# A change to a kernel

A Trainium2 kernel in raw Bass. Each change is traced through the code before it is run; then its result is given, and at the end why.

## The inputs

From the reference program:

~~~python
kernel_name = 'mk_cond_seq_d2_seqx_r8_be7c54'
~~~

The reference program's inputs, by name, type and shape:

~~~text
x: float32 [4, 256, 128]
cond_1024: float32 [4, 128]
L0_cond_norm1_w: float32 [128]
L0_cond_film1_w: float32 [128, 256]
L0_cond_film1_b: float32 [256]
L0_cond_q_w: float32 [128, 128]
L0_cond_q_b: float32 [128]
L0_cond_k_w: float32 [128, 128]
L0_cond_k_b: float32 [128]
L0_cond_v_w: float32 [128, 128]
L0_cond_v_b: float32 [128]
L0_cond_proj_w: float32 [128, 128]
L0_cond_proj_b: float32 [128]
L0_cond_norm2_w: float32 [128]
L0_cond_film2_w: float32 [128, 256]
L0_cond_film2_b: float32 [256]
L0_cond_mlp_w1: float32 [128, 512]
L0_cond_mlp_b1: float32 [512]
L0_cond_mlp_w2: float32 [512, 128]
L0_cond_mlp_b2: float32 [128]
L1_cond_W_ada: float32 [128, 128]
L1_cond_b_ada: float32 [128]
L1_cond_ln1_g: float32 [128]
L1_cond_ln1_b: float32 [128]
L1_cond_Wqkv: float32 [3072, 128]
L1_cond_qn_g: float32 [64]
L1_cond_qn_b: float32 [64]
L1_cond_kn_g: float32 [64]
L1_cond_kn_b: float32 [64]
L1_cond_Wout: float32 [128, 1024]
L1_cond_mlp_g: float32 [128]
L1_cond_mlp_b: float32 [128]
L1_cond_Wgate: float32 [8, 128]
L1_cond_fc1s: float32 [8, 512, 128]
L1_cond_b1s: float32 [8, 512]
L1_cond_fc2s: float32 [8, 128, 512]
L1_cond_b2s: float32 [8, 128]
~~~

## The kernel

This version passes the check below. Parts that the changes do not touch are left out, as marked.

~~~python
import concourse.bass as bass
from concourse import mybir
from contextlib import ExitStack
B, N, D = 4, 256, 128
TOK = B * N
P = 128
NT = TOK // P
TB = N // P
FF = 4 * D
FC = FF // P
H, HD = 16, 64
NP = H // 2
UP = 2 * B
E, DD = 8, 512
EC = DD // P
CAP = TOK // E
GR = P // E
VD = HD + 1
EPS0, EPS1 = 1e-6, 1e-5
SCALE0 = float(D) ** -0.5
COLS = {}
for _name, _n in (("norm1_w", 1), ("film1_b", 2), ("q_b", 1), ("k_b", 1), ("v_b", 1), ("norm2_w", 1),
                  ("film2_b", 2), ("mlp_b1", FC), ("b_ada", 1), ("ln1_g", 1), ("ln1_b", 1), ("qn_g", 1),
                  ("qn_b", 1), ("kn_g", 1), ("kn_b", 1), ("mlp_g", 1), ("mlp_b", 1), ("b1s", E * EC)):
    COLS[_name] = sum(n for _, n in COLS.values()), _n
NCOL = sum(n for _, n in COLS.values())
SHIFTS = [28] + list(range(24, -1, -4))
NR = len(SHIFTS)
CONST32 = {"ident": (0, P), "iota": (P, P), "step": (2 * P, NR)}
NCONST = 2 * P + NR
STAGES = 30
MEAN_WAVE, CENTRE_WAVE, HIGH_WAVE, LOW_WAVE = 9, 10, 18, 22
WAVES = STAGES + (1 + UP) // 2 + 1
NORM_SLOTS = [(2 * b + 2, 1, b) for b in range(B)]
SUM_SLOTS = [(2 * b + 3, 1, b) for b in range(B)]
TURN_SLOTS = [(2 * b + 5, 1, b) for b in range(B - 1)] + [(3, 0, B - 1)]
WOUT_PARTS = {3: [(0, 0), (0, 1)], 9: [(1, 5), (1, 6)], **{s: [(1, s - 4), (0, s - 2)] for s in range(4, 9)}}
HALVES = ((0, 0), (0, 1), (1, 0))
def in_range(p, dp):
    return not isinstance(p, int) or 0 <= p + dp < NP
def has_unit(p, s):
    return not isinstance(p, int) or 0 <= UP * p + s < UP * NP
def qkv_bank(p, t):
    return 3 if isinstance(p, int) and p == 0 and t % 2 == 0 else 4
def wait(eng, semaphore, value):
    if not isinstance(value, int) or value > 0:
        eng.wait_ge(semaphore, value)
def run_layers(eng, stages, once, slot_):
    for w in range(WAVES):
        for k, work in reversed(stages):
            if 0 <= w - k < B:
                work(w - k)
        if w in once:
            once[w]()
        for s in range(2, 2 + UP):
            if w == STAGES + (s - 1) // 2:
                slot_(-1, s)
    with eng.Fori(0, NP - 2) as p:
        for s in range(2, 2 + UP):
            slot_(p, s)
    for p in range(NP - 2, NP):
        for s in range(2, 2 + UP):
            slot_(p, s)
def conditioned_sequence_kernel(nc, x, cols, cond, film1_w, film2_w, wqkvp0, w_ada, mlp_w1, mlp_w2, rows,
                                wqkv, wout, wgate, fc1, fc2, b2s, const32, consti, constm, out):
    f32, bf16, f16, i32 = mybir.dt.float32, mybir.dt.bfloat16, mybir.dt.float16, mybir.dt.int32
    ALU, ACT, AX = mybir.AluOpType, mybir.ActivationFunctionType, mybir.AxisListType
    ds = bass.ds
    ctx = ExitStack()
    with ctx:
        def sb(name, shape, dt=f32):
            return ctx.enter_context(nc.sbuf_tensor(name, shape, dt))
        def sem(name):
            return ctx.enter_context(nc.semaphore(name))
        PS = ctx.enter_context(nc.psum_tensor("banks", [P, 8, 512], f32))
# ... lines 76 to 97 left out
        ident = c32[:, 0:P]
        mhalf = sb("mhalf", [P, 2 * 4])
        def col(name, i=0):
            o = COLS[name][0] + i
            return cols_sb[:, o:o + 1]
# ... lines 103 to 132 left out
        OH = reuse_b[:, :].bitcast(bf16).rearrange("p (t e c) -> p t e c", t=NT, e=E)
        def part(i):
            return reuse_c[:, i * TOK:(i + 1) * TOK]
        def rows_of(ap):
            return ap.rearrange("p (t d) -> p t d", d=D)
# ... lines 138 to 146 left out
        qk_raw = sb("qk_raw", [P, NT, 2 * P])
        qk_sq = sb("qk_sq", [P, TB, 2 * P])
        qk_ss = sb("qk_ss", [P, 8])
        qk_var = sb("qk_var", [P, 8])
        qk_rs = sb("qk_rs", [P, 8])
# ... lines 152 to 191 left out
        mhalf_rdy, xpb_rdy, x1b_rdy, ones_rdy, wsum_rdy, wc_rdy, w16_rdy, h16_rdy = (
            sem(n) for n in ("mhalf_rdy", "xpb_rdy", "x1b_rdy", "ones_rdy", "wsum_rdy", "wc_rdy", "w16_rdy",
                             "h16_rdy"))
        ph_rdy, v_copied = sem("ph_rdy"), sem("v_copied")
# ... lines 196 to 202 left out
        qkv_mm, qkv_copied, sq_rdy, qkss_rdy, var_rdy, rs1_rdy, qkn_rdy, qkt_mm, qk_rdy = (
            sem(n) for n in ("qkv_mm", "qkv_copied", "sq_rdy", "qkss_rdy", "var_rdy", "rs1_rdy", "qkn_rdy",
                             "qkt_mm", "qk_rdy"))
# ... lines 206 to 220 left out
        def tiles(t, b):
            return t[:, b * TB:(b + 1) * TB, :]
# ... lines 223 to 226 left out
        def _(sp):
            xv = x.rearrange("(t p) d -> p t d", p=P)
            for b in range(B):
                sp.dma_start(tiles(x0, b), tiles(xv, b)).then_inc(x_in[b], 16)
            sp.dma_start(w0[:, :, :], wqkvp0).then_inc(l0_in, 16)
            sp.dma_start(rows_sb[:, :, :], rows).then_inc(l0_in, 16)
            sp.dma_start(w1_sb[:, :], mlp_w1).then_inc(mlp_in, 16)
            sp.dma_start(w2_sb[:, :, :], mlp_w2).then_inc(mlp_in, 16)
            sp.dma_start(wqkv_sb[:, :, :, :], wqkv).then_inc(qkvw_in, 16)
            sp.dma_start(wout_sb[:, :, :], wout).then_inc(out_in, 16)
            sp.dma_start(wgate_sb[:, :], wgate).then_inc(out_in, 16)
            sp.dma_start(ci[:, :], consti).then_inc(out_in, 16)
            sp.dma_start(cm[:, :, :], constm).then_inc(out_in, 16)
            sp.dma_start(b2_sb[:, :, :], b2s).then_inc(fc_in, 16)
            sp.dma_start(fc2_sb[:, :, :, :], fc2).then_inc(fc_in, 16)
            sp.wait_ge(w16_rdy, 2)
            sp.dma_start(fc1_sb[:, :, :], fc1).then_inc(fc_in, 16)
            ov = out.rearrange("(t p) d -> p t d", p=P)
            for i in range(2):
                sp.wait_ge(out_rdy, i + 1)
                sp.dma_start(ov[:, 4 * i:4 * i + 4, :], y_out[:, 4 * i:4 * i + 4, :]).then_inc(out_st, 16)
            sp.wait_ge(out_st, 32)
        @block.gpsimd
        def _(pool):
            steps = [0]
            def rstd(dst, tmp, src, scale, eps, done):
                n = src.shape[1]
                nc.gpsimd.tensor_scalar(tmp, src, scale, eps, ALU.mult, ALU.add).then_inc(pool_step, 1)
                steps[0] += 1
                pool.wait_ge(pool_step, steps[0])
                nc.gpsimd.tensor_tensor(dst, tmp, mhalf[:, 0:n], ALU.pow).then_inc(done, 1)
            nc.gpsimd.memset(mhalf[:, :], -0.5).then_inc(mhalf_rdy, 1)
            nc.gpsimd.memset(vv[:, 0, :, :, HD:VD], 1.0).then_inc(ones_rdy, 1)
            nc.gpsimd.memset(vv[:, 1, :, :, HD:VD], 0.0).then_inc(ones_rdy, 1)
            nc.gpsimd.memset(zero[:, :], 0.0).then_inc(ones_rdy, 1)
            pool.wait_ge(mhalf_rdy, 1)
            def norm0(b):
                pool.wait_ge(ss_rdy[0], b + 1)
                sl = slice(b * TB, (b + 1) * TB)
                rstd(rs[0][:, sl], var[0][:, sl], ss[0][:, sl], 1.0 / D, EPS0, rs_rdy[0])
            def add_proj_b(b):
                pool.wait_ge(l0_in, 32)
                pool.wait_ge(x_in[b], 16)
                nc.gpsimd.tensor_tensor(tiles(xpb, b), tiles(x0, b),
                                        rows_sb[:, 0:1, :].broadcast_to([P, TB, D]), ALU.add).then_inc(xpb_rdy, 1)
            def centre_weights():
                pool.wait_ge(wsum_rdy, 1)
                nc.gpsimd.tensor_tensor(wqkv_sb[:, :, 0:2, :].rearrange("p a g (h c) -> p a (g h) c", c=HD),
                                        wqkv_sb[:, :, 0:2, :].rearrange("p a g (h c) -> p a (g h) c", c=HD),
                                        wmean[:, :, :].unsqueeze(3).broadcast_to([P, NP, 4, HD]),
                                        ALU.add).then_inc(wc_rdy, 1)
            def norm1(b):
                sl = slice(b * TB, (b + 1) * TB)
                pool.wait_ge(ss_rdy[1], b + 1)
                rstd(rs[1][:, sl], var[1][:, sl], ss[1][:, sl], 1.0 / D, EPS0, rs_rdy[1])
            def add_mlp_b2(b):
                pool.wait_ge(x1_rdy, b + 1)
                nc.gpsimd.tensor_tensor(tiles(x1b, b), tiles(x1, b),
                                        rows_sb[:, 1:2, :].broadcast_to([P, TB, D]), ALU.add).then_inc(x1b_rdy, 1)
            def norm2(b):
                sl = slice(b * TB, (b + 1) * TB)
                pool.wait_ge(ss_rdy[2], b + 1)
                rstd(rs[2][:, sl], var[2][:, sl], mv[:, 0, sl, 1], 1.0, EPS1, rs_rdy[2])
            def slot_(p, s):
                for s0, dp, b in NORM_SLOTS:
                    if s != s0 or not in_range(p, dp):
                        continue
                    g = 4 * p + 4 * dp + b
                    raw = qk_raw[:, b * TB:(b + 1) * TB, :]
                    first = isinstance(p, int) and p < 0
                    if not first:
                        pool.wait_ge(qkv_copied, 2 * g + 2)
                        nc.gpsimd.tensor_tensor(qk_sq[:, :, :], raw, raw, ALU.mult).then_inc(sq_rdy, 1)
                    pool.wait_ge(var_rdy, g + 1)
                    nc.gpsimd.tensor_tensor(qk_rs[:, :], qk_var[:, :], mhalf[:, :], ALU.pow).then_inc(rs1_rdy, 1)
                    if first:
                        continue
                    pool.wait_ge(rs1_rdy, g + 1)
                    nc.gpsimd.tensor_tensor(
                        raw.rearrange("p t (h c) -> p (t h) c", c=HD),
                        raw.rearrange("p t (h c) -> p (t h) c", c=HD),
                        qk_rs[:, :].unsqueeze(2).broadcast_to([P, 4 * TB, HD]), ALU.mult).then_inc(qkn_rdy, 1)
            run_layers(pool, ((1, norm0), (5, add_proj_b), (17, norm1), (20, add_mlp_b2), (25, norm2)),
                       {CENTRE_WAVE: centre_weights}, slot_)
            pool.wait_ge(ss_rdy[3], 1)
            rstd(rs[3][:, :], var[3][:, :], mv[:, 1, :, 1], 1.0, EPS1, rs_rdy[3])
            pool.wait_ge(xn3_rdy, 1)
            nc.gpsimd.tensor_copy(xh[:, 0, :, :], xn[1][:, :, :]).then_inc(xh_rdy, 1)
            pool.wait_ge(xh_rdy, 1)
            nc.gpsimd.tensor_tensor(xh[:, 1, :, :], xn[1][:, :, :], xh[:, 0, :, :],
                                    ALU.subtract).then_inc(xh_rdy, 1)
        def wout_product(pe, mm, i, a):
            for t in range(4 * i, 4 * i + 4):
                pe.wait_ge(ot_rdy, 4 * a + t // TB + 1)
                last = mm(PS[:, 4 + i, (t % 4) * P:(t % 4 + 1) * P], oT[:, a, t * P:(t + 1) * P],
                          wout_sb[:, a, :], start=(a == 0 and t % 4 == 0), stop=(a == NP - 1),
                          skip_group_check=True)
            return last
        def experts_pe(pe, mm, tr):
            for i in range(2):
                wout_product(pe, mm, i, NP - 1).then_inc(wo_mm, 1)
            for i in range(2):
# ... lines 329 to 357 left out
            for t in range(NT):
                pe.wait_ge(oh_rdy, t + 1)
                for i in range(2):
                    for j in range(2):
                        last = mm(PS[:, i, :], xh[:, j, t, :], OH[:, t, 4 * i:4 * i + 4, :],
                                  start=(t == 0 and j == 0), stop=(t == NT - 1 and j == 1))
                    if t == NT - 1:
                        last.then_inc(gath_mm, 1)
# ... lines 366 to 411 left out
        def _(pe):
# ... lines 413 to 421 left out
            def transposes(i, src, bank0, b):
                pe.wait_ge(xn_rdy[i], b + 1)
                for t in range(TB):
                    last = tr(PS[:, bank0 + b, t * P:(t + 1) * P], src[:, b * TB + t, :], ident)
                last.then_inc(t_done[i], 1)
            def ada():
                pe.wait_ge(silu_rdy, 1)
                pe.wait_ge(film_rdy, 1)
                mm(PS[:, 7, 0:B], wada_sb[:, :], silu[:, 3, :], start=True, stop=True).then_inc(ada_mm, 1)
            def qkv0(b):
                pe.wait_ge(l0_in, 32)
                pe.wait_ge(h_rdy[0], b + 1)
                if b == B - 1:
                    pe.wait_ge(film_rdy, 2)
                h = hT[0][:, b * N:(b + 1) * N]
                mm(PS[:, 4 + b, 0:N], w0[:, 0, :], h, start=True, stop=True)
                mm(PS[:, 4 + b, N:2 * N], w0[:, 1, :], h, start=True, stop=True)
                for t in range(TB):
                    last = mm(PS[:, b, t * P:(t + 1) * P], h[:, t * P:(t + 1) * P], w0[:, 2, :],
                              start=True, stop=True)
                last.then_inc(qkv0_mm, 1)
            def scores0(b):
                pe.wait_ge(qk0_rdy, b + 1)
                for t in range(TB):
                    last = mm(PS[:, 4 + b, t * N:(t + 1) * N], qT0[:, b * N + t * P:b * N + (t + 1) * P],
                              kT0[:, b * N:(b + 1) * N], start=True, stop=True)
                last.then_inc(s0_mm, 1)
            def turn_probs0(b):
                pe.wait_ge(pn0_rdy, b + 1)
                pe.wait_ge(v0_rdy, b + 1)
                for m in range(TB):
                    for t in range(TB):
                        last = tr(PS[:, b, m * N + t * P:m * N + (t + 1) * P], pn0[:, b, t, m * P:(m + 1) * P],
                                  ident)
                last.then_inc(pt0_mm, 1)
            def values0(b):
                pe.wait_ge(pt0_rdy, b + 1)
                for m in range(TB):
                    last = mm(PS[:, 4 + b, 0:N], v0[:, b * TB + m, :], pT0[:, b, m, :],
                              start=(m == 0), stop=(m == TB - 1))
                last.then_inc(o0_mm, 1)
            def project0(b):
                pe.wait_ge(o0_rdy, b + 1)
                for t in range(TB):
                    last = mm(PS[:, b, t * P:(t + 1) * P], oT0[:, b * N + t * P:b * N + (t + 1) * P], w0[:, 3, :],
                              start=True, stop=True)
                last.then_inc(proj_mm, 1)
            def mlp_up(b):
                pe.wait_ge(mlp_in, 32)
                pe.wait_ge(h_rdy[1], b + 1)
                for c in range(FC):
                    last = mm(PS[:, b + 4 * (c // 2), (c % 2) * N:(c % 2 + 1) * N], w1_sb[:, c * P:(c + 1) * P],
                              hT[1][:, b * N:(b + 1) * N], start=True, stop=True)
                    if c % 2:
                        last.then_inc(up_mm, 1)
            def mlp_down(b):
                pe.wait_ge(gel_rdy, b + 1)
                for t in range(TB):
                    for c in range(FC):
                        last = mm(PS[:, b, t * P:(t + 1) * P],
                                  gel[:, c, b * N + t * P:b * N + (t + 1) * P], w2_sb[:, c, :],
                                  start=(c == 0), stop=(c == FC - 1))
                last.then_inc(down_mm, 1)
            def scores(p, s, b, hh):
                u = UP * p + s
                pe.wait_ge(qk_rdy, 4 * (p + s // UP) + b + 1)
                wait(pe, exp_rdy, u - 1)
                hs = slice(hh * HD, (hh + 1) * HD)
                for t in range(TB):
                    last = mm(PS[:, s % 2, t * N:(t + 1) * N], qT[hs, b, t * P:(t + 1) * P], kT[hs, b, :],
                              start=True, stop=True)
                last.then_inc(s_mm, 1)
            def one(p):
                return slice(p, p + 1) if isinstance(p, int) else ds(p, 1)
            def make_qkv(p, t):
                g = NT * p + t
                nt, np_ = (t + 1) % NT, p + (t + 1) // NT
                first = isinstance(p, int) and p <= 0
                if first:
                    wait(pe, v_copied, g - 1)
                    if g >= 1:
                        pe.wait_ge(qkv_copied, g)
                    if np_ == 0:
                        pe.wait_ge(h16_rdy, 2 * (nt // TB) + 2)
                else:
                    wait(pe, v_copied, g)
                bank = qkv_bank(p, t)
                if in_range(np_, 0):
                    for n, (i, j) in enumerate(HALVES):
                        last = mm(PS[:, bank, 0:2 * P], h16[:, i, nt * P:(nt + 1) * P],
                                  wqkv16[:, j, one(np_), 0:2 * P], start=(n == 0), stop=(n == 2))
                if in_range(p, 0):
                    for n, (i, j) in enumerate(HALVES):
                        last = mm(PS[:, bank, 2 * P:3 * P], h16[:, i, t * P:(t + 1) * P],
                                  wqkv16[:, j, one(p), 2 * P:3 * P], start=(n == 0), stop=(n == 2))
                last.then_inc(qkv_mm, 1)
            def turn_probs(p, s):
                u = UP * p + s
                pe.wait_ge(exp_rdy, u + 1)
                wait(pe, pt_rdy, u - 1)
                for m in range(TB):
                    for t in range(TB):
                        last = tr(PS[:, 2 + s % 2, m * N + t * P:m * N + (t + 1) * P],
                                  pr[:, s % 2, t, m * P:(m + 1) * P], ident)
                last.then_inc(pt_mm, 1)
            def turn_qk(p, b):
                g = 4 * p + b
                pe.wait_ge(qkn_rdy, g + 1)
                wait(pe, qk_rdy, g)
                for i in range(2):
                    for t in range(TB):
                        last = tr(PS[:, 5, i * N + t * P:i * N + (t + 1) * P], qk_raw[:, b * TB + t, i * P:(i + 1) * P],
                                  ident)
                last.then_inc(qkt_mm, 1)
            def values(p, s):
                u, b, hh = UP * p + s, (s % UP) // 2, s % 2
                pe.wait_ge(pt_rdy, u + 1)
                wait(pe, o_rdy, u)
                for t in range(TB):
                    for m in range(TB):
                        for n, (i, j) in enumerate(HALVES):
                            last = mm(PS[:, 6, t * VD:(t + 1) * VD], pT[:, s % 2, i, m, t * P:(t + 1) * P],
                                      vv[:, j, b * TB + m, hh, :], start=(m == 0 and n == 0),
                                      stop=(m == TB - 1 and n == 2))
                last.then_inc(pv_mm, 1)
            def turn_out(p, b):
                g = 4 * p + b
                pe.wait_ge(o_rdy, 2 * g + 2)
                if isinstance(p, int):
                    wait(pe, ot_rdy, g)
                for t in range(TB):
                    last = tr(PS[:, 7, t * P:(t + 1) * P], on[:, b * TB + t, :], ident)
                last.then_inc(ot_mm, 1)
            def first_qk():
                pe.wait_ge(w16_rdy, 2)
                pe.wait_ge(x2_rdy, B)
                make_qkv(-1, NT - 1)
            def slot_(p, s):
                if has_unit(p, s + 1):
                    scores(p, s + 1, (s + 1) % UP // 2, (s + 1) % 2)
                if has_unit(p, s):
                    if isinstance(p, int) and p < 0:
                        pe.wait_ge(ones_rdy, 3)
                        if s == 1 + UP:
                            pe.wait_ge(v_copied, NT - 1)
                    turn_probs(p, s)
                for s0, dp, b in TURN_SLOTS:
                    if s == s0 and in_range(p, dp):
                        turn_qk(p + dp, b)
                if s in (3, 5, 7, 9) and in_range(p, 0):
                    turn_out(p, (s - 3) // 2)
                if has_unit(p, s - 1):
                    values(p, s - 1)
                if in_range(p, 1):
                    make_qkv(p + 1, s - 2)
                elif s > 2:
                    pe.wait_ge(out_in, 64)
                    pe.wait_ge(v_copied, NT * NP)
                    if s > 3:
                        pe.wait_ge(qk_rdy, 4 * NP)
                    for i, a in WOUT_PARTS[s]:
                        wout_product(pe, mm, i, a)
            run_layers(pe, ((3, lambda b: transposes(0, xn[0], 0, b)), (5, qkv0), (7, scores0), (11, turn_probs0),
                            (13, values0), (15, project0), (19, lambda b: transposes(1, xn[1], 4, b)),
                            (21, mlp_up), (23, mlp_down), (27, lambda b: transposes(2, xn[0], 4, b))),
                       {4: ada, STAGES - 1: first_qk}, slot_)
            experts_pe(pe, mm, tr)
        @block.scalar
        def _(act):
            av = nc.scalar.activation
            act.dma_start(cols_sb[:, :], cols).then_inc(film_in, 16)
            act.dma_start(cond_sb[:, :], cond).then_inc(film_in, 16)
            act.dma_start(film_w[0][:, :], film1_w).then_inc(film_in, 16)
            act.dma_start(film_w[1][:, :], film2_w).then_inc(film_in, 16)
            act.dma_start(c32[:, :], const32).then_inc(const_in, 16)
            act.dma_start(wada_sb[:, :], w_ada).then_inc(const_in, 16)
            act.wait_ge(film_in, 64)
            av(silu[:, 0, :], cond_sb[:, :], ACT.Exp, scale=-1.0).then_inc(silu_exp, 1)
            def turned(i, bank0, scale, bias, b):
                act.wait_ge(t_done[i], b + 1)
                av(hT[i][:, b * N:(b + 1) * N], PS[:, bank0 + b, 0:N], ACT.Identity, scale=scale,
                   bias=bias).then_inc(h_rdy[i], 1)
            def film0(b):
                act.wait_ge(film_rdy, 1)
                turned(0, 0, fA[0][:, b:b + 1], fB[0][:, b:b + 1], b)
            def film1(b):
                turned(1, 4, fA[1][:, b:b + 1], fB[1][:, b:b + 1], b)
            def affine1(b):
                act.wait_ge(film_rdy, 3)
                turned(2, 4, col("ln1_g"), fB[2][:, b:b + 1], b)
            def bias_qk0(b):
                act.wait_ge(qkv0_mm, b + 1)
                av(qT0[:, b * N:(b + 1) * N], PS[:, 4 + b, 0:N], ACT.Identity, scale=SCALE0, bias=qbs[:, :])
                av(kT0[:, b * N:(b + 1) * N], PS[:, 4 + b, N:2 * N], ACT.Identity,
                   bias=col("k_b")).then_inc(qk0_rdy, 1)
            def exps0(b):
                act.wait_ge(nm0_rdy, b + 1)
                for t in range(TB):
                    last = av(p0[:, b, t, :], PS[:, 4 + b, t * N:(t + 1) * N], ACT.Exp, bias=nm0[:, b, t:t + 1],
                              accum_out=sum0[:, b, t:t + 1])
                last.then_inc(exp0_rdy, 1)
            def bias_v0(b):
                act.wait_ge(o0_mm, b + 1)
                av(oT0[:, b * N:(b + 1) * N], PS[:, 4 + b, 0:N], ACT.Identity, bias=col("v_b")).then_inc(o0_rdy, 1)
            def high_weights():
                act.wait_ge(wc_rdy, 1)
                av(w_half[0], w_all, ACT.Copy).then_inc(w16_rdy, 1)
            def gelu0(b):
                for c in range(FC):
                    if c % 2 == 0:
                        act.wait_ge(up_mm, 2 * b + c // 2 + 1)
                    last = av(gel[:, c, b * N:(b + 1) * N], PS[:, b + 4 * (c // 2), (c % 2) * N:(c % 2 + 1) * N],
                              ACT.Gelu, bias=col("mlp_b1", c))
                last.then_inc(gel_rdy, 1)
            def copy_qkv(p, t):
                g = NT * p + t
                act.wait_ge(qkv_mm, g + 2)
                nt, np_ = (t + 1) % NT, p + (t + 1) // NT
                bank = qkv_bank(p, t)
                if in_range(np_, 0):
                    last = av(qk_raw[:, nt, :], PS[:, bank, 0:2 * P], ACT.Copy)
                if not in_range(p, 0):
                    last.then_inc(qkv_copied, 1)
                    return
                av(vv[:, 0, t, :, 0:HD], PS[:, bank, 2 * P:3 * P].rearrange("p (h c) -> p h c", c=HD),
                   ACT.Copy).then_inc(qkv_copied, 1)
            def exps(p, s):
                u = UP * p + s
                act.wait_ge(nm_rdy, u + 1)
                wait(act, pt_mm, u - 1)
                for t in range(TB):
                    last = av(pr[:, s % 2, t, :], PS[:, s % 2, t * N:(t + 1) * N], ACT.Exp,
                              bias=nm[:, s % 2, t:t + 1])
                last.then_inc(exp_rdy, 1)
            def norm_qk(p, b):
                g = 4 * p + b
                act.wait_ge(qkt_mm, g + 1)
                av(qT[:, b, :], PS[:, 5, 0:N], ACT.Identity, scale=qg8[:, 0:1], bias=qg8[:, 1:2])
                av(kT[:, b, :], PS[:, 5, N:2 * N], ACT.Identity, scale=col("kn_g"),
                   bias=col("kn_b")).then_inc(qk_rdy, 1)
            def copy_out(p, b):
                g = 4 * p + b
                act.wait_ge(ot_mm, g + 1)
                pp = slice(p, p + 1) if isinstance(p, int) else ds(p, 1)
                av(oT[:, pp, b * N:(b + 1) * N], PS[:, 7, 0:N], ACT.Copy).then_inc(ot_rdy, 1)
            def copy_high(p, s):
                u = UP * p + s
                act.wait_ge(pt_mm, u + 1)
                wait(act, pv_mm, u - 1)
                av(pT[:, s % 2, 0, :, :], PS[:, 2 + s % 2, :].rearrange("p (m n) -> p m n", n=N),
                   ACT.Copy).then_inc(ph_rdy, 1)
            def slot_(p, s):
                if has_unit(p, s):
                    copy_high(p, s)
                if has_unit(p, s + 1):
                    exps(p, s + 1)
                if in_range(p, 1):
                    copy_qkv(p + 1, s - 2)
                for s0, dp, b in TURN_SLOTS:
                    if s == s0 and in_range(p, dp):
                        norm_qk(p + dp, b)
                if s in (3, 5, 7, 9) and in_range(p, 0):
                    copy_out(p, (s - 3) // 2)
            run_layers(act, ((4, film0), (6, bias_qk0), (9, exps0), (14, bias_v0), (20, film1), (22, gelu0),
                             (28, affine1)),
                       {HIGH_WAVE: high_weights, STAGES - 1: lambda: copy_qkv(-1, NT - 1)}, slot_)
            for i in range(2):
                act.wait_ge(x3t_mm, i + 1)
                av(x3T[:, 512 * i:512 * (i + 1)], PS[:, 2 + i, :], ACT.Copy).then_inc(x3t_rdy, 1)
            act.wait_ge(lsub_rdy, 1)
            av(lexp[:, :, :], lsub[:, :, :], ACT.Exp).then_inc(lexp_rdy, 1)
            for i in range(2):
                act.wait_ge(gt_mm, i + 1)
                av(V[:, 512 * i:512 * (i + 1)], PS[:, 5 + i, :], ACT.Copy).then_inc(v_rdy, 1)
            act.wait_ge(nmr_rdy, 1)
            for t in range(NT):
                last = av(xn[1][:, t, :], x3[:, t, :], ACT.Identity, scale=rs[3][:, t:t + 1], bias=nmr[:, t:t + 1])
            last.then_inc(xn3_rdy, 1)
            def copy_slots(t):
                act.wait_ge(oht_mm, t + 1)
                av(ohT[:, :, t * P:(t + 1) * P], PS[:, 2 + t % 4, :].bitcast(bf16).rearrange(
                    "p (e n) -> p e n", e=E), ACT.Copy).then_inc(oht_rdy, 1)
            for t in range(NT - 1):
                copy_slots(t)
            for i in range(2):
                act.wait_ge(gath_mm, i + 1)
                av(gT[:, 4 * i:4 * i + 4, :], PS[:, i, :].rearrange("p (e c) -> p e c", c=CAP), ACT.Identity,
                   scale=col("mlp_g"), bias=col("mlp_b")).then_inc(g_rdy, 1)
            copy_slots(NT - 1)
            for e in range(E):
# ... lines 712 to 714 left out
                for c in range(EC):
                    last = av(hid[:, e % 2, c, :], PS[:, e % 2, c * CAP:(c + 1) * CAP], ACT.Gelu_apprx_tanh,
                              bias=col("b1s", e * EC + c))
                last.then_inc(hid_rdy, 1)
        @block.vector
        def _(dve):
            ts, tt, stt = nc.vector.tensor_scalar, nc.vector.tensor_tensor, nc.vector.scalar_tensor_tensor
            red, cp = nc.vector.tensor_reduce, nc.vector.tensor_copy
            steps = [0]
            def link(ins):
                ins.then_inc(dve_step, 1)
                steps[0] += 1
                dve.wait_ge(dve_step, steps[0])
            def row_stats(i, src, n):
                link(nc.vector.bn_stats(stats[:, i, n, :], src[:, n, :]))
                return nc.vector.bn_aggr(mv[:, i, n, :], stats[:, i, n, :])
            def squares(i, src, b):
                for t in range(TB):
                    n = b * TB + t
                    if n >= 2 or i:
                        dve.wait_ge(dve_step, steps[0])
                    last = nc.vector.tensor_tensor_reduce(out=sq[:, t, :], in0=src[:, n, :], in1=src[:, n, :],
                                                          scale=1.0, scalar=0.0, op0=ALU.mult, op1=ALU.add,
                                                          accum_out=ss[i][:, n:n + 1])
                last.then_inc(ss_rdy[i], 1)
            def scaled(i, src, dst, b):
                dve.wait_ge(rs_rdy[i], b + 1)
                for t in range(TB):
                    n = b * TB + t
                    last = ts(dst[:, n, :], src[:, n, :], rs[i][:, n:n + 1], None, ALU.mult)
                last.then_inc(xn_rdy[i], 1)
            def squares0(b):
                dve.wait_ge(x_in[b], 16)
                if b:
                    dve.wait_ge(ss_rdy[0], b)
                squares(0, x0, b)
            def film():
                dve.wait_ge(silu_exp, 1)
                link(ts(silu[:, 1, :], silu[:, 0, :], 1.0, None, ALU.add))
                link(nc.vector.reciprocal(silu[:, 2, :], silu[:, 1, :]))
                tt(silu[:, 3, :], cond_sb[:, :], silu[:, 2, :], ALU.mult).then_inc(silu_rdy, 1)
                ts(film1c[:, 0:1], col("film1_b", 0), 1.0, None, ALU.add)
                ts(film1c[:, 1:2], col("film2_b", 0), 1.0, None, ALU.add)
# ... lines 758 to 764 left out
                last.then_inc(film_rdy, 1)
            def shift1():
                dve.wait_ge(ada_mm, 1)
                ts(fB[2][:, :], PS[:, 7, 0:B], col("b_ada"), col("ln1_b"), ALU.add, ALU.add).then_inc(film_rdy, 1)
                ts(qg8[:, 0:1], col("qn_g"), HD ** -0.5, None, ALU.mult)
                ts(qg8[:, 1:2], col("qn_b"), HD ** -0.5, None, ALU.mult).then_inc(film_rdy, 1)
            def copy_v0(b):
                dve.wait_ge(qkv0_mm, b + 1)
                cp(tiles(v0, b), PS[:, b, 0:N].rearrange("p (t d) -> p t d", d=D)).then_inc(v0_rdy, 1)
            def row_max0(b):
                dve.wait_ge(s0_mm, b + 1)
                red(nm0[:, b, :], PS[:, 4 + b, :].rearrange("p (t m) -> p t m", m=N), AX.X, ALU.max,
                    negate=True).then_inc(nm0_rdy, 1)
            def normalize0(b):
                dve.wait_ge(exp0_rdy, b + 1)
                link(nc.vector.reciprocal(rec0[:, b, :], sum0[:, b, :]))
                for t in range(TB):
                    last = ts(pn0[:, b, t, :], p0[:, b, t, :], rec0[:, b, t:t + 1], None, ALU.mult)
                last.then_inc(pn0_rdy, 1)
            def copy_probs0(b):
                dve.wait_ge(pt0_mm, b + 1)
                cp(pT0[:, b, :, :], PS[:, b, :].rearrange("p (t m) -> p t m", m=N)).then_inc(pt0_rdy, 1)
            def mean_weights():
                dve.wait_ge(qkvw_in, 16)
                link(red(wsum[:, :, :], wqkv_sb[:, :, 0:2, :].rearrange("p a g (h c) -> p a (g h) c", c=HD), AX.X,
                         ALU.add))
                ts(wmean[:, :, :], wsum[:, :, :], -1.0 / HD, None, ALU.mult).then_inc(wsum_rdy, 1)
            def low_weights():
                dve.wait_ge(w16_rdy, 1)
                tt(w_half[1], w_all, w_half[0], ALU.subtract).then_inc(w16_rdy, 1)
            def residual1(b):
                dve.wait_ge(proj_mm, b + 1)
                dve.wait_ge(xpb_rdy, b + 1)
                tt(tiles(x1, b), PS[:, b, 0:N].rearrange("p (t d) -> p t d", d=D), tiles(xpb, b),
                   ALU.add).then_inc(x1_rdy, 1)
                dve.wait_ge(x1_rdy, b + 1)
                if b:
                    dve.wait_ge(ss_rdy[1], b)
                else:
                    dve.wait_ge(ss_rdy[0], B)
                squares(1, x1, b)
            def residual2(b):
                dve.wait_ge(down_mm, b + 1)
                dve.wait_ge(x1b_rdy, b + 1)
                tt(tiles(x2, b), PS[:, b, 0:N].rearrange("p (t d) -> p t d", d=D), tiles(x1b, b),
                   ALU.add).then_inc(x2_rdy, 1)
                dve.wait_ge(x2_rdy, b + 1)
                for t in range(TB):
                    last = row_stats(0, x2, b * TB + t)
                last.then_inc(ss_rdy[2], 1)
            def normed2(b):
                dve.wait_ge(rs_rdy[2], b + 1)
                dve.wait_ge(t_done[0], b + 1)
                for t in range(TB):
                    n = b * TB + t
                    last = ts(xn[0][:, n, :], x2[:, n, :], mv[:, 0, n, 0:1], rs[2][:, n:n + 1], ALU.subtract,
                              ALU.mult)
                last.then_inc(xn_rdy[2], 1)
            def halve_input(b):
                dve.wait_ge(h_rdy[2], b + 1)
                h = hT[2][:, b * N:(b + 1) * N]
                cp(h16[:, 0, b * N:(b + 1) * N], h).then_inc(h16_rdy, 1)
                dve.wait_ge(h16_rdy, 2 * b + 1)
                tt(h16[:, 1, b * N:(b + 1) * N], h, h16[:, 0, b * N:(b + 1) * N], ALU.subtract).then_inc(h16_rdy, 1)
            def row_max(p, s):
                u = UP * p + s
                dve.wait_ge(s_mm, u + 1)
                wait(dve, exp_rdy, u - 1)
                red(nm[:, s % 2, :], PS[:, s % 2, :].rearrange("p (t m) -> p t m", m=N), AX.X, ALU.max,
                    negate=True).then_inc(nm_rdy, 1)
            def copy_low(p, s):
                u = UP * p + s
                dve.wait_ge(ph_rdy, u + 1)
                tt(pT[:, s % 2, 1, :, :], PS[:, 2 + s % 2, :].rearrange("p (m n) -> p m n", n=N),
                   pT[:, s % 2, 0, :, :], ALU.subtract).then_inc(pt_rdy, 1)
            def copy_v_low(p, t):
                g = NT * p + t
                dve.wait_ge(qkv_copied, g + 2)
                tt(vv[:, 1, t, :, 0:HD], PS[:, qkv_bank(p, t), 2 * P:3 * P].rearrange("p (h c) -> p h c", c=HD),
                   vv[:, 0, t, :, 0:HD], ALU.subtract).then_inc(v_copied, 1)
            def scale_qk(b):
                dve.wait_ge(rs1_rdy, b + 1)
                raw = qk_raw[:, b * TB:(b + 1) * TB, :].rearrange("p t (h c) -> p (t h) c", c=HD)
                tt(raw, raw, qk_rs[:, :].unsqueeze(2).broadcast_to([P, 4 * TB, HD]), ALU.mult).then_inc(qkn_rdy, 1)
            def sum_squares(p, b, first):
                g = 4 * p + b
                raw = qk_raw[:, b * TB:(b + 1) * TB, :]
                if first:
                    dve.wait_ge(qkv_copied, 2 * g + 2)
                    wait(dve, var_rdy, g)
                    tt(qk_sq[:, :, :], raw, raw, ALU.mult).then_inc(sq_rdy, 1)
                dve.wait_ge(sq_rdy, g + 1)
                red(qk_ss[:, :], qk_sq[:, :, :].rearrange("p t (h c) -> p (t h) c", c=HD), AX.X,
                    ALU.add).then_inc(qkss_rdy, 1)
                dve.wait_ge(qkss_rdy, g + 1)
                wait(dve, rs1_rdy, g)
                ts(qk_var[:, :], qk_ss[:, :], 1.0 / HD, EPS1, ALU.mult, ALU.add).then_inc(var_rdy, 1)
            def normalize(p, s):
                u, b, hh = UP * p + s, (s % UP) // 2, s % 2
                dve.wait_ge(pv_mm, u + 1)
                o = PS[:, 6, 0:TB * VD].rearrange("p (t c) -> p t c", c=VD)
                nc.vector.reciprocal(rec[:, s % 2, :], o[:, :, HD]).then_inc(rec_rdy, 1)
                dve.wait_ge(rec_rdy, u + 1)
                tt(on[:, b * TB:(b + 1) * TB, hh * HD:(hh + 1) * HD], o[:, :, 0:HD],
                   rec[:, s % 2, :].unsqueeze(2).broadcast_to([P, TB, HD]), ALU.mult).then_inc(o_rdy, 1)
            def slot_(p, s):
                if has_unit(p, s + 1):
                    row_max(p, s + 1)
                first = isinstance(p, int) and p < 0
                for s0, dp, b in SUM_SLOTS:
                    if s == s0 and in_range(p, dp):
                        if first and b:
                            scale_qk(b - 1)
                        sum_squares(p + dp, b, first)
                if has_unit(p, s - 1):
                    normalize(p, s - 1)
                if has_unit(p, s):
                    copy_low(p, s)
                if in_range(p, 1):
                    copy_v_low(p + 1, s - 2)
                if first and s == 1 + UP:
                    scale_qk(B - 1)
            run_layers(dve, ((0, squares0), (2, lambda b: scaled(0, x0, xn[0], b)), (6, copy_v0), (8, row_max0),
                             (10, normalize0), (12, copy_probs0), (16, residual1),
                             (18, lambda b: scaled(1, x1, xn[1], b)), (24, residual2), (26, normed2),
                             (29, halve_input)),
                       {3: film, 5: shift1, MEAN_WAVE: mean_weights, LOW_WAVE: low_weights}, slot_)
            for i in range(2):
                dve.wait_ge(wo_mm, i + 1)
                tt(x3[:, 4 * i:4 * i + 4, :], PS[:, 4 + i, :].rearrange("p (t d) -> p t d", d=D),
                   x2[:, 4 * i:4 * i + 4, :], ALU.add).then_inc(x3_rdy, 1)
            dve.wait_ge(x3_rdy, 2)
            for t in range(NT):
                last = row_stats(1, x3, t)
            last.then_inc(ss_rdy[3], 1)
            dve.wait_ge(lg_mm, 1)
            lg = PS[:, 0, 0:NT * E].rearrange("p (t e) -> p t e", e=E)
            link(red(lmax[:, :], lg, AX.X, ALU.max))
            tt(lsub[:, :, :], lg, lmax[:, :].unsqueeze(2).broadcast_to([P, NT, E]), ALU.subtract).then_inc(lsub_rdy, 1)
            dve.wait_ge(lexp_rdy, 1)
            link(red(lsum[:, :], lexp[:, :, :], AX.X, ALU.add))
            link(nc.vector.reciprocal(lrec[:, :], lsum[:, :]))
            link(tt(gate[:, :, :].rearrange("p e t -> p t e"), lexp[:, :, :],
                    lrec[:, :].unsqueeze(2).broadcast_to([P, NT, E]), ALU.mult))
            cp(gx[:, :, :, :], gate[:, :, :].rearrange("p e t -> p t e").unsqueeze(3).broadcast_to([P, NT, E, GR]))\
                .then_inc(gx_rdy, 1)
            cp(gx2[:, :, :, :], gate[:, :, :].unsqueeze(3).broadcast_to([P, E, NT, 2])).then_inc(gx_rdy, 1)
            cp(g3[:, :, :, 0], gate[:, :, :]).then_inc(g3_rdy, 1)
            dve.wait_ge(g3_rdy, 1)
            link(tt(gr[:, 0, :, :], gate[:, :, :], g3[:, :, :, 0], ALU.subtract))
            cp(g3[:, :, :, 1], gr[:, 0, :, :]).then_inc(g3_rdy, 1)
            dve.wait_ge(g3_rdy, 2)
            link(tt(gr[:, 1, :, :], gr[:, 0, :, :], g3[:, :, :, 1], ALU.subtract))
            cp(g3[:, :, :, 2], gr[:, 1, :, :]).then_inc(g3_rdy, 1)
            cp(iotab[:, :], c32[:, P:2 * P]).then_inc(constb_rdy, 1)
# ... lines 920 to 922 left out
            dve.wait_ge(rs_rdy[3], 1)
            stt(nmr[:, :], mv[:, 1, :, 0], -1.0, rs[3][:, :], ALU.mult, ALU.mult).then_inc(nmr_rdy, 1)
            dve.wait_ge(gt_mm, 3)
            link(cp(V2[:, :], PS[:, 7, 0:P]))
# ... lines 927 to 930 left out
            with dve.Fori(0, NR) as r:
# ... lines 932 to 935 left out
                ts(okb[:, :], cnt[:, 0:1], float(CAP), None, ALU.is_ge).then_inc(ok_rdy, 1)
                tt(prefix[:, :], prefix[:, :], digit[:, :], ALU.bitwise_or).then_inc(prefix_rdy, 1)
                dve.wait_ge(prefix_rdy, r + 1)
                tt(trial[:, :], prefix[:, :], ci[:, ds(r + 1, 1)], ALU.bitwise_or).then_inc(trial_rdy, 1)
                dve.wait_ge(k_mm, r + 1)
                ts(digit[:, :], PS[:, 4, 0:1], -1.0, c32[:, ds(r + 2 * P, 1)], ALU.add, ALU.mult)\
                    .then_inc(dig_rdy, 1)
                dve.wait_ge(dig_rdy, r + 1)
                dve.wait_ge(trial_rdy, r + 1)
                tt(thr[:, :], trial[:, :], digit[:, :], ALU.bitwise_or).then_inc(thr_rdy, 1)
            dve.wait_ge(thr_rdy, NR + 1)
            kth = thr[:, :].bitcast(f32)
# ... lines 948 to 957 left out
            dve.wait_ge(off_mm, 1)
            stt(slot[:, :], scan2[:, :], PS[:, 6, 0:1], mask[:, :], ALU.add, ALU.mult).then_inc(slot_rdy, 1)
            dve.wait_ge(slot_mm, 1)
            link(cp(slotT[:, :, :, :], PS[:, 7, 0:P].rearrange("p (e t j) -> p e t j", t=NT, j=2)))
# ... lines 962 to 969 left out
            tt(b2_sb[:, :, :], b2_sb[:, :, :], wsel[:, :].unsqueeze(2).broadcast_to([P, E, D]),
               ALU.mult).then_inc(b2w_rdy, 1)
            dve.wait_ge(b2w_rdy, 1)
            for f in range(E):
# ... lines 974 to 980 left out
                link(cp(y2[:, f % 2, 0, :], y))
                tt(y2[:, f % 2, 1, :], y, y2[:, f % 2, 0, :], ALU.subtract).then_inc(y_rdy, 1)
            for i in range(2):
                dve.wait_ge(sum_mm, i + 1)
                tt(y_out[:, 4 * i:4 * i + 4, :], PS[:, 6 + i, :].rearrange("p (t d) -> p t d", d=D),
                   x3[:, 4 * i:4 * i + 4, :], ALU.add).then_inc(out_rdy, 1)
def kernel(**inputs):
# ... lines 988 to 995 left out
    for n in ("qn_g", "qn_b", "kn_g", "kn_b"):
        columns[n] = np.tile(g1(n), 2)
# ... lines 998 to 1004 left out
    tile_of, first = part % GR // 2, (part % 2 == 0)[:, None]
# ... lines 1006 to 1020 left out
    args = [nc.dram_tensor(k, v.shape, mybir.dt.from_np(v.dtype), kind="ExternalInput").ap()
            for k, v in arrays.items()]
    args.append(nc.dram_tensor("out_0", (TOK, D), mybir.dt.float32, kind="ExternalOutput").ap())
# ... lines 1024 to 1027 left out
~~~

## The check

Each version is built for the chip and then run in the instruction-level simulator with its race detector on. The run must end, and the outputs must be finite and agree with the reference within bounds. A version can fail by a data race, a semaphore race, a deadlock, NaN or inf, wrong values, a read of memory that it has not written, or a refusal by the build. The simulator fills memory that was never written with NaN and refuses most reads of bytes that still belong to an earlier tile.

## Change 1, to the kernel above

~~~diff
--- before.py
+++ after.py
@@ -30,7 +30,7 @@
 NCONST = 2 * P + NR
 STAGES = 30
 MEAN_WAVE, CENTRE_WAVE, HIGH_WAVE, LOW_WAVE = 9, 10, 18, 22
-WAVES = STAGES + (1 + UP) // 2 + 1
+WAVES = STAGES + UP
 NORM_SLOTS = [(2 * b + 2, 1, b) for b in range(B)]
 SUM_SLOTS = [(2 * b + 3, 1, b) for b in range(B)]
 TURN_SLOTS = [(2 * b + 5, 1, b) for b in range(B - 1)] + [(3, 0, B - 1)]
@@ -45,16 +45,15 @@
 def wait(eng, semaphore, value):
     if not isinstance(value, int) or value > 0:
         eng.wait_ge(semaphore, value)
-def run_layers(eng, stages, once, slot_):
+def run_layers(eng, stages, once, first_slot, slot_):
     for w in range(WAVES):
         for k, work in reversed(stages):
             if 0 <= w - k < B:
                 work(w - k)
         if w in once:
             once[w]()
-        for s in range(2, 2 + UP):
-            if w == STAGES + (s - 1) // 2:
-                slot_(-1, s)
+        if w >= STAGES:
+            first_slot(w - STAGES + 2)
     with eng.Fori(0, NP - 2) as p:
         for s in range(2, 2 + UP):
             slot_(p, s)
@@ -287,27 +286,30 @@
                 sl = slice(b * TB, (b + 1) * TB)
                 pool.wait_ge(ss_rdy[2], b + 1)
                 rstd(rs[2][:, sl], var[2][:, sl], mv[:, 0, sl, 1], 1.0, EPS1, rs_rdy[2])
+            def first_slot(s):
+                b = s - 2
+                if b < B:
+                    pool.wait_ge(var_rdy, b + 1)
+                    if b:
+                        pool.wait_ge(qkn_rdy, b)
+                    nc.gpsimd.tensor_tensor(qk_rs[:, :], qk_var[:, :], mhalf[:, :], ALU.pow).then_inc(rs1_rdy, 1)
             def slot_(p, s):
                 for s0, dp, b in NORM_SLOTS:
                     if s != s0 or not in_range(p, dp):
                         continue
                     g = 4 * p + 4 * dp + b
                     raw = qk_raw[:, b * TB:(b + 1) * TB, :]
-                    first = isinstance(p, int) and p < 0
-                    if not first:
-                        pool.wait_ge(qkv_copied, 2 * g + 2)
-                        nc.gpsimd.tensor_tensor(qk_sq[:, :, :], raw, raw, ALU.mult).then_inc(sq_rdy, 1)
+                    pool.wait_ge(qkv_copied, 2 * g + 2)
+                    nc.gpsimd.tensor_tensor(qk_sq[:, :, :], raw, raw, ALU.mult).then_inc(sq_rdy, 1)
                     pool.wait_ge(var_rdy, g + 1)
                     nc.gpsimd.tensor_tensor(qk_rs[:, :], qk_var[:, :], mhalf[:, :], ALU.pow).then_inc(rs1_rdy, 1)
-                    if first:
-                        continue
                     pool.wait_ge(rs1_rdy, g + 1)
                     nc.gpsimd.tensor_tensor(
                         raw.rearrange("p t (h c) -> p (t h) c", c=HD),
                         raw.rearrange("p t (h c) -> p (t h) c", c=HD),
                         qk_rs[:, :].unsqueeze(2).broadcast_to([P, 4 * TB, HD]), ALU.mult).then_inc(qkn_rdy, 1)
             run_layers(pool, ((1, norm0), (5, add_proj_b), (17, norm1), (20, add_mlp_b2), (25, norm2)),
-                       {CENTRE_WAVE: centre_weights}, slot_)
+                       {CENTRE_WAVE: centre_weights}, first_slot, slot_)
             pool.wait_ge(ss_rdy[3], 1)
             rstd(rs[3][:, :], var[3][:, :], mv[:, 1, :, 1], 1.0, EPS1, rs_rdy[3])
             pool.wait_ge(xn3_rdy, 1)
@@ -556,14 +558,30 @@
                 pe.wait_ge(w16_rdy, 2)
                 pe.wait_ge(x2_rdy, B)
                 make_qkv(-1, NT - 1)
+            def first_slot(s):
+                b = s - 2
+                if b < B:
+                    make_qkv(0, TB * b)
+                    if b < B - 1:
+                        make_qkv(0, TB * b + 1)
+                if s >= UP - 1:
+                    scores(-1, s + 1, (s + 1) % UP // 2, (s + 1) % 2)
+                if s >= UP:
+                    if s == UP:
+                        pe.wait_ge(ones_rdy, 3)
+                    else:
+                        pe.wait_ge(v_copied, NT - 1)
+                    turn_probs(-1, s)
+                if 0 <= b - 3 < B - 1:
+                    turn_qk(0, b - 3)
+                if b == B:
+                    make_qkv(0, NT - 1)
+                if s > UP:
+                    values(-1, s - 1)
             def slot_(p, s):
                 if has_unit(p, s + 1):
                     scores(p, s + 1, (s + 1) % UP // 2, (s + 1) % 2)
                 if has_unit(p, s):
-                    if isinstance(p, int) and p < 0:
-                        pe.wait_ge(ones_rdy, 3)
-                        if s == 1 + UP:
-                            pe.wait_ge(v_copied, NT - 1)
                     turn_probs(p, s)
                 for s0, dp, b in TURN_SLOTS:
                     if s == s0 and in_range(p, dp):
@@ -584,7 +602,7 @@
             run_layers(pe, ((3, lambda b: transposes(0, xn[0], 0, b)), (5, qkv0), (7, scores0), (11, turn_probs0),
                             (13, values0), (15, project0), (19, lambda b: transposes(1, xn[1], 4, b)),
                             (21, mlp_up), (23, mlp_down), (27, lambda b: transposes(2, xn[0], 4, b))),
-                       {4: ada, STAGES - 1: first_qk}, slot_)
+                       {4: ada, STAGES - 1: first_qk}, first_slot, slot_)
             experts_pe(pe, mm, tr)
         @block.scalar
         def _(act):
@@ -682,9 +700,28 @@
                         norm_qk(p + dp, b)
                 if s in (3, 5, 7, 9) and in_range(p, 0):
                     copy_out(p, (s - 3) // 2)
+            def first_slot(s):
+                b = s - 2
+                if b < B:
+                    copy_qkv(0, TB * b)
+                    act.wait_ge(qkv_copied, 2 * b + 2)
+                    if b:
+                        act.wait_ge(var_rdy, b)
+                    raw = qk_raw[:, b * TB:(b + 1) * TB, :]
+                    av(qk_sq[:, :, :], raw, ACT.Square).then_inc(sq_rdy, 1)
+                    if b < B - 1:
+                        copy_qkv(0, TB * b + 1)
+                elif b == B:
+                    copy_qkv(0, NT - 1)
+                if s >= UP:
+                    copy_high(-1, s)
+                if s >= UP - 1:
+                    exps(-1, s + 1)
+                if 0 <= b - 3 < B - 1:
+                    norm_qk(0, b - 3)
             run_layers(act, ((4, film0), (6, bias_qk0), (9, exps0), (14, bias_v0), (20, film1), (22, gelu0),
                              (28, affine1)),
-                       {HIGH_WAVE: high_weights, STAGES - 1: lambda: copy_qkv(-1, NT - 1)}, slot_)
+                       {HIGH_WAVE: high_weights, STAGES - 1: lambda: copy_qkv(-1, NT - 1)}, first_slot, slot_)
             for i in range(2):
                 act.wait_ge(x3t_mm, i + 1)
                 av(x3T[:, 512 * i:512 * (i + 1)], PS[:, 2 + i, :], ACT.Copy).then_inc(x3t_rdy, 1)
@@ -846,13 +883,8 @@
                 dve.wait_ge(rs1_rdy, b + 1)
                 raw = qk_raw[:, b * TB:(b + 1) * TB, :].rearrange("p t (h c) -> p (t h) c", c=HD)
                 tt(raw, raw, qk_rs[:, :].unsqueeze(2).broadcast_to([P, 4 * TB, HD]), ALU.mult).then_inc(qkn_rdy, 1)
-            def sum_squares(p, b, first):
+            def sum_squares(p, b):
                 g = 4 * p + b
-                raw = qk_raw[:, b * TB:(b + 1) * TB, :]
-                if first:
-                    dve.wait_ge(qkv_copied, 2 * g + 2)
-                    wait(dve, var_rdy, g)
-                    tt(qk_sq[:, :, :], raw, raw, ALU.mult).then_inc(sq_rdy, 1)
                 dve.wait_ge(sq_rdy, g + 1)
                 red(qk_ss[:, :], qk_sq[:, :, :].rearrange("p t (h c) -> p (t h) c", c=HD), AX.X,
                     ALU.add).then_inc(qkss_rdy, 1)
@@ -867,28 +899,40 @@
                 dve.wait_ge(rec_rdy, u + 1)
                 tt(on[:, b * TB:(b + 1) * TB, hh * HD:(hh + 1) * HD], o[:, :, 0:HD],
                    rec[:, s % 2, :].unsqueeze(2).broadcast_to([P, TB, HD]), ALU.mult).then_inc(o_rdy, 1)
+            def first_slot(s):
+                b = s - 2
+                if b < B:
+                    copy_v_low(0, TB * b)
+                    sum_squares(0, b)
+                    if b < B - 1:
+                        copy_v_low(0, TB * b + 1)
+                elif b == B:
+                    copy_v_low(0, NT - 1)
+                if 0 < b <= B:
+                    scale_qk(b - 1)
+                if s >= UP - 1:
+                    row_max(-1, s + 1)
+                if s > UP:
+                    normalize(-1, s - 1)
+                if s >= UP:
+                    copy_low(-1, s)
             def slot_(p, s):
                 if has_unit(p, s + 1):
                     row_max(p, s + 1)
-                first = isinstance(p, int) and p < 0
                 for s0, dp, b in SUM_SLOTS:
                     if s == s0 and in_range(p, dp):
-                        if first and b:
-                            scale_qk(b - 1)
-                        sum_squares(p + dp, b, first)
+                        sum_squares(p + dp, b)
                 if has_unit(p, s - 1):
                     normalize(p, s - 1)
                 if has_unit(p, s):
                     copy_low(p, s)
                 if in_range(p, 1):
                     copy_v_low(p + 1, s - 2)
-                if first and s == 1 + UP:
-                    scale_qk(B - 1)
             run_layers(dve, ((0, squares0), (2, lambda b: scaled(0, x0, xn[0], b)), (6, copy_v0), (8, row_max0),
                              (10, normalize0), (12, copy_probs0), (16, residual1),
                              (18, lambda b: scaled(1, x1, xn[1], b)), (24, residual2), (26, normed2),
                              (29, halve_input)),
-                       {3: film, 5: shift1, MEAN_WAVE: mean_weights, LOW_WAVE: low_weights}, slot_)
+                       {3: film, 5: shift1, MEAN_WAVE: mean_weights, LOW_WAVE: low_weights}, first_slot, slot_)
             for i in range(2):
                 dve.wait_ge(wo_mm, i + 1)
                 tt(x3[:, 4 * i:4 * i + 4, :], PS[:, 4 + i, :].rearrange("p (t d) -> p t d", d=D),
~~~

### Trace

1. Hunks in diff order.
 - `WAVES` becomes 38. `run_layers` calls `first_slot(s)` once per wave: w=30..37 gives s=2..9.
 - Pool: `first_slot` does the pow into `qk_rs` for b=0..3, with a new `qkn_rdy` wait. `slot_` loses its `first` branches.
 - PE: `first_slot` issues `make_qkv(0,0..7)` two at a time (banks 3 and 4), `turn_qk(0,0..2)` (bank 5), scores (banks 0, 1), turns (banks 2, 3) and values (bank 6).
 - Act: the same for its copies, plus `Square` into `qk_sq` with `sq_rdy`.
 - DVE: `sum_squares` loses its multiply and two waits. `first_slot` moves `scale_qk(b-1)` after `sum_squares(0,b)`.

2. Coverage against the old calls. Old `has_unit(-1, s)` needs s>=8, so scores ran at s=7,8,9, turns at 8,9 and values at 9. The new tests `s >= UP - 1`, `s >= UP`, `s > UP` give the same. QKV: s=2 gives t=0,1; s=3 gives 2,3; s=4 gives 4,5; s=5 gives 6; s=6 gives 7. Act and DVE use the same list. `turn_qk` and `norm_qk` run for b=0,1,2 at s=5,6,7, and b=3 stays at (3,0,3) in the main loop. `scale_qk` runs 0..3 at s=3..6. Every count reaches its old total.

3. Are the QKV banks free in time? `make_qkv(0,0)` writes bank 3, and `first_qk` already waited `x2_rdy` 4, so `residual2(3)` has read it. `make_qkv(0,1)` (bank 4) waits `qkv_copied` 1, the copy of (-1,7). `make_qkv(0,2)` (bank 3) waits `v_copied` 1 and `qkv_copied` 2. `make_qkv(0,3)` (bank 4) waits `v_copied` 2 and `qkv_copied` 3. `make_qkv(0,7)` waits `v_copied` 6, whose last increment is the bank 4 reader for t=5. Main `make_qkv(1,0)` waits `v_copied` 8. Each bank's last reader is covered, so no collision arises.

4. Is h16 there, given the new wave placement? `make_qkv(0,1)` has nt=2 and waits `h16_rdy` 4, from `halve_input(1)`, which DVE issues at w=30 before `first_slot(2)`. `make_qkv(0,3)` waits 6, from w=31. `make_qkv(0,5)` at w=32 waits 8, from `halve_input(3)` at w=32, before `first_slot(4)`. That one needs `affine1(3)`, which Act issues at w=31 ahead of `first_slot(3)`, which in turn needs `transposes(2,...,3)` at PE w=30, ahead of PE `first_slot(2)`. No cycle here.

5. Does Square read filled tiles? At b=0, `copy_qkv(0,0)` writes `qk_raw` tile 1 and lifts `qkv_copied` to 2. Tile 0 came with (-1,7). `act.wait_ge(qkv_copied, 2 * b + 2)` is 2. At b=3, `copy_qkv(0,6)` writes tile 7 and gives 8, and the wait is 8. Tile 6 came with (0,5). The qk copy carries no increment of its own, but the V copy behind it does, and the Trainium skill gives ScalarE a strict FIFO queue. The read-after-write is also explicitly waited. Square is a listed ScalarE function, and both operands are fp32 SBUF of shape [128,2,256].

6. Can Square(b) overwrite `qk_sq` while DVE reduces it? Act waits `var_rdy` b. `var_rdy` b follows a wait on `qkss_rdy` b, which the reduce increments, so the reader is finished. The removed `wait(dve, var_rdy, g)` also protected `qk_ss`: the reduce of g writes it after the ts of g-1 read it. DVE now waits `sq_rdy` g+1, which Act increments only after seeing `var_rdy` g. The protection survives through Act.

7. The reordered scale. DVE s=3: `sum_squares(0,1)` comes before `scale_qk(0)`. Question: can Pool overwrite `qk_rs` with b=1 before `scale_qk(0)` reads it? `var_rdy` 2 no longer implies the scale is done. Pool waits `qkn_rdy` b, here 1, incremented by `scale_qk(0)` itself. For b=3 it waits 3, by `scale_qk(2)` at s=5. After that, main g=4 waits `var_rdy` 5, from `sum_squares(1,0)` issued on DVE at p=0, s=3, behind `scale_qk(3)` at s=6. That rests on DVE's strict FIFO and closes. `qk_var`: the ts of g waits `rs1_rdy` g, the pow that read it.

8. Does that new wait close a cycle? `sum_squares(0,2)` needs `rs1_rdy` 2; Pool needs `var_rdy` 2 and `qkn_rdy` 1, both from DVE s=3. `scale_qk(3)` at s=6 needs `rs1_rdy` 4; Pool needs `var_rdy` 4 and `qkn_rdy` 3, both from DVE s=5. Act's Square(3) needs `var_rdy` 3, DVE s=4. All lead backwards.

9. Semaphores with two producers. `sq_rdy`: Act gives 1..4 and Pool gives 5 onward. Pool saw `var_rdy` 4 in `first_slot(5)`, which follows `sq_rdy` 4, so the fifth cannot stand in for the fourth. The same wait orders Pool's first write of `qk_sq` after Square(3) and its reduce. `qkn_rdy`: DVE gives 1..4 and Pool the fifth, after `var_rdy` 5, behind `scale_qk(3)`. No ambiguity.

10. `copy_qkv(0,7)` now runs at s=6 and writes tile 0 for pair 1. Has pair 0's tile 0 been turned? It waits `qkv_mm` 9. PE issues `turn_qk(0,0)` at s=5 and `turn_qk(0,1)` at s=6, both before `make_qkv(0,7)`, and matmuls complete in program order. `copy_qkv(1,1)` (tile 2) and `copy_qkv(1,3)` (tile 4) in the main loop are later than the turns of b=1 and 2. `copy_qkv(1,5)` (tile 6), at s=7, follows `turn_qk(0,3)` at s=3.

11. PE/Act/DVE progress. s=5: `turn_qk(0,0)` needs `qkn_rdy` 1 (DVE s=3), and Act's `norm_qk(0,0)` follows. s=6: `turn_qk(0,1)` needs `qkn_rdy` 2 (DVE s=4) and `qk_rdy` 1 (Act s=5). Then come `make_qkv(0,7)`, Act's copy (`qkv_copied` 9) and DVE's `copy_v_low(0,7)`. s=7: scores u=0 need `qk_rdy` 1; row max and exps follow; `turn_qk(0,2)` needs `qkn_rdy` 3 and `qk_rdy` 2. Act's `norm_qk(0,2)` comes after exps u=0, which needs only scores and row max. s=8: the turn needs `exp_rdy` 1, Act's `copy_high` needs `pt_mm` 1, exps u=1 needs `nm_rdy` 2. s=9: turn u=1 needs `exp_rdy` 2, values u=0 needs `pt_rdy` 1 from DVE s=8, and DVE normalize needs `pv_mm` 1. All resolve.

12. Other banks. Turn u=1 writes bank 3. Its last user t=6 is read by `copy_v_low(0,6)`, the seventh `v_copied`, and PE waits `NT - 1` = 7. Bank 5 at `turn_qk(0,0)` and bank 6 at values held layer transposes; PE's `h16_rdy` 8 wait implies all `affine1` reads. Values need V tiles 0 and 1 (`v_copied` 7) and the ones (`ones_rdy` 3 at s=8). Tile 7 is covered by `v_copied` 8 at main s=2, before any b=3 unit.

13. No fault found. The riskiest new access is Pool's pow into `qk_rs` now that `scale_qk(b-1)` trails `sum_squares(0,b)`; it is closed by `pool.wait_ge(qkn_rdy, b)`. Next is Square over `qk_sq`, closed by `act.wait_ge(var_rdy, b)`. The arithmetic is unchanged apart from the squaring engine. The forecast is that the version passes.

Verdict before the run: it passes the check (chance of passing: 91 in 100).

### Result

The version passed the check.

## Why change 1 passed

A near version failed with a data race:

~~~text
RaceCondition: Single-core race (core 0)
WRITE(qk_raw) without proper synchronization with prior op READ(qk_raw) which is PE instruction #185, but this WRITE is only synchronized with PE instructions through #184.
Prior Instruction I-520 :  PE Matmult wait:S[qkn_rdy]>=1 out=[dt.float32@banks_set+2560:[[4096, 128], [1, 128]]] in=[dt.float32@c32_set:[[264, 128], [1, 128]], dt.float32@qk_raw_set:[[2048, 128], [1, 128]]] start_tensor_calc=True stop_tensor_calc=True is_transpose=True tile_size=(128, 128) tile_position=(0, 0) 
[cut]
~~~

From that version to this one:

~~~diff
--- before.py
+++ after.py
@@ -563,5 +563,6 @@
                 if b < B:
                     make_qkv(0, TB * b)
-                    make_qkv(0, TB * b + 1)
+                    if b < B - 1:
+                        make_qkv(0, TB * b + 1)
                 if s >= UP - 1:
                     scores(-1, s + 1, (s + 1) % UP // 2, (s + 1) % 2)
@@ -574,4 +575,6 @@
                 if 0 <= b - 3 < B - 1:
                     turn_qk(0, b - 3)
+                if b == B:
+                    make_qkv(0, NT - 1)
                 if s > UP:
                     values(-1, s - 1)
@@ -707,5 +710,8 @@
                     raw = qk_raw[:, b * TB:(b + 1) * TB, :]
                     av(qk_sq[:, :, :], raw, ACT.Square).then_inc(sq_rdy, 1)
-                    copy_qkv(0, TB * b + 1)
+                    if b < B - 1:
+                        copy_qkv(0, TB * b + 1)
+                elif b == B:
+                    copy_qkv(0, NT - 1)
                 if s >= UP:
                     copy_high(-1, s)
@@ -899,5 +905,8 @@
                     copy_v_low(0, TB * b)
                     sum_squares(0, b)
-                    copy_v_low(0, TB * b + 1)
+                    if b < B - 1:
+                        copy_v_low(0, TB * b + 1)
+                elif b == B:
+                    copy_v_low(0, NT - 1)
                 if 0 < b <= B:
                     scale_qk(b - 1)
~~~

The easiest place to break is `qk_raw` tile 0. `copy_qkv(0, 7)` has `nt` = 0 and `np_` = 1, so it writes pair 1's data where pair 0's tile 0 still has to be transposed by `turn_qk(0, 0)`. Its only wait is `act.wait_ge(qkv_mm, g + 2)`, that is 9, so it is ordered only after PE work up to `make_qkv(0, 7)`.

In the passing version `turn_qk(0, 0)` is issued at s=5 and `turn_qk(0, 1)` at s=6. Only then does `if b == B: make_qkv(0, NT - 1)` run. The Trainium skill's TensorE page says matmuls complete in program order, so `qkv_mm` 9 also covers the transposes.

The near version issued `make_qkv(0, TB * b + 1)` at b=3, s=5, ahead of `turn_qk(0, 0)` in the same slot. The message fits: PE #185 is a transpose waiting `S[qkn_rdy]>=1`, reads `qk_raw`, and writes at 2560 = 5 * 512, bank 5. The write was synchronized only through #184, likely the last matmul of `make_qkv(0, 7)`. The writing instruction is cut from the message, but among the calls that the diff moves only the Act copy in `copy_qkv(0, 7)` writes `qk_raw`. The rule that two accesses need an order comes from the message. What the near version does on a chip is not run.

The trace in hindsight. The forecast was right. Step 10 decided it: it asked whether tile 0 had been turned, found `qkv_mm` 9, and placed both turns before `make_qkv(0,7)`. That is exactly the near version's fault. Step 13 ranked the `qk_rs` overwrite as riskiest instead; its closure by `pool.wait_ge(qkn_rdy, b)` holds.

Step 1 is false in "`make_qkv(0,0..7)` two at a time": t=6 is issued alone at s=5 and t=7 alone at s=6, as step 2 states. The other waits and counts recount correctly. The pass agrees with steps 8 and 11 on progress and with steps 6, 7 and 9 on ordering in the simulator; it settles nothing about the chip. No step rested on left-out lines.

To carry over. When a software-pipelined prologue is rescheduled and one step loads the next pair's data into a shared buffer, check that the semaphore its copy waits on is incremented after the old data's last reader in the producing engine's order.
